# A change to a kernel

A Trainium2 kernel in raw Bass. Each change is traced through the code before it is run; then its result is given, and at the end why.

## The inputs

The reference program's inputs, by name, type and shape:

~~~text
x: float32 [4, 128, 512]
ctx_1024: float32 [4, 2048, 512]
_lenS2: int32 [4]
L0_xattn_Wq: float32 [512, 1024]
L0_xattn_Wk: float32 [512, 1024]
L0_xattn_Wv: float32 [512, 1024]
L0_xattn_Wo: float32 [1024, 512]
L0_xattn_q_norm_w: float32 [64]
L0_xattn_k_norm_w: float32 [64]
L0_attn_w_qkv: float32 [512, 3, 16, 64]
L0_attn_b_qkv: float32 [3, 16, 64]
L0_attn_w_out: float32 [16, 64, 512]
L0_attn_b_out: float32 [512]
L0_ffn_w_gate: float32 [1536, 512]
L0_ffn_w_up: float32 [1536, 512]
L0_ffn_w_down: float32 [512, 1536]
~~~

## The kernel

This version passes the check below. Parts that the changes do not touch are left out, as marked.

~~~python
from contextlib import ExitStack
import concourse.bass as bass
from concourse import mybir
F32 = mybir.dt.float32
F32R = mybir.dt.float32r
F16 = mybir.dt.float16
BF16 = mybir.dt.bfloat16
I32 = mybir.dt.int32
ALU = mybir.AluOpType
ACT = mybir.ActivationFunctionType
AX_X = mybir.AxisListType.X
ABSMAX = bass.bass_isa.ReduceOp.absmax
P = 128
B = 4
D = 512
KD = D // P
S = 2048
HEADS, HD = 16, 64
E = HEADS * HD
HH = 8
HALVES = HEADS // HH
CHUNK = 512
TILES = CHUNK // P
CHUNKS = S // CHUNK
UNITS = HALVES * B
GROUPS = HEADS // 2
PROJS = B * GROUPS * CHUNKS
PARTS = 2 * PROJS
SCORE_LAG, EXP_LAG, PV_LAG = 7, 15, 18
CTX_RAWS, KTS, VS, PROBS, PTS, QS = 4, 3, 11, 10, 3, 3
PIECES = 3 * 12
WGROUP = 4
W_FIRST, W_EVERY, W_BATCH = 2, 3, PIECES // B
# ... lines 34 to 36 left out
S_FIRST, S_EVERY, S_BATCH = 5, 4, 14
# ... lines 38 to 48 stand in the diff
KF = FF // P
# ... lines 50 to 52 left out
C_UP, W_UP = 256.0, 8192.0
CW = 1.0 / (C_UP * W_UP)
Q_UP, K_UP, V_UP, P_UP = 32.0, 1024.0, 16.0, 4096.0
W2_UP = 16.0
# ... lines 57 to 60 left out
NEG = -1e30
LOWEST = -3e38
def wait(eng, semaphore, value):
    if not isinstance(value, int) or value > 0:
        eng.wait_ge(semaphore, value)
# ... lines 66 to 84 stand in the diff
        resid = sb("resid", [P, B, D], F32)
        q_kept = nc.dram_tensor("q_kept", [B, HALVES, P, 2, HH // 2, P], F16, kind="Internal").ap()
        w_kept = nc.dram_tensor("w_kept", [PIECES, P, 2 * D], F16, kind="Internal").ap()
        ident = sb("ident", [P, P], F32)
        ident16 = sb("ident16", [P, P], F16)
# ... lines 90 to 95 stand in the diff
        arena = sb("arena", [P, 8 * KD * E], F16)
        wkv_hi, wkv_lo = (arena[:, 8192 * i:8192 * (i + 1)].rearrange("p (k g n) -> p k g n", k=KD, g=GROUPS)
# ... lines 98 to 102 left out
        wt = [w_qkv_at[:, j // 8, j // 2 % 4, j % 2 * E:(j % 2 + 1) * E] if j < 16 else w_qkv_at[:, (j - 16) // 4, j % 4, 2 * E:3 * E]
              for j in range(2 * KF)]
        products = [t.bitcast(F32) for t in wt[:KF]]
        wt = [t.rearrange("p (a i) -> p a i", i=P) for t in wt]
# ... lines 107 to 109 left out
        wt_in = sems(whole, " ".join(f"wt_in{i}" for i in range(PIECES // WGROUP)))
        with ExitStack() as attn:
            ot = sb("ot", [P, B, 2, GROUPS, P], F16, attn)
            o_parts = [sb(f"o_parts{i}", [P, 2, P], F16, attn) for i in range(2)]
# ... lines 114 to 119 stand in the diff
        feed_forward(nc, sems, sb, bank, locals(), out)
def project(nc, to, x_hi, x_lo, w_hi, w_lo, between=None):
    n = len(x_hi)
    for k in range(n):
        if between:
            between(k)
        nc.tensor.matmul(to, x_hi[k], w_hi[k], start=(k == 0), stop=False)
        nc.tensor.matmul(to, x_hi[k], w_lo[k], start=False, stop=False)
# ... lines 128 to 134 stand in the diff
            g[n] for n in ("resid", "ot", "xt", "wo_at", "w_qkv_at", "side_kept", "side_in", "ot_in", "xt_in", "o_parts", "bqk"))
# ... lines 136 to 138 left out
        ident, ident16 = g["ident"], g["ident16"]
# ... lines 140 to 153 left out
        mean_var = sb("ln1_mean_var", [P, B, 2], F32, c)
        rstd = sb("ln1_rstd", [P, B], F32, c)
# ... lines 156 to 162 left out
        v_both = [sb(f"v_both{i}", [P, TILES, 2, 2, VW], F16, c) for i in range(VS)]
        v_hi, v_lo = ([v[:, :, :, part, :] for v in v_both] for part in range(2))
        probs = [sb(f"probs{i}", [P, CHUNK], F32, c) for i in range(PROBS)]
        p_parts = [sb(f"p_parts{i}", [P, 2, CHUNK], F16, c) for i in range(PTS)]
# ... lines 167 to 173 stand in the diff
        left = sb("left", [P, B, CHUNKS], F32, c)
# ... lines 175 to 181 left out
        w_turned = [sb(f"ffn_turned{i}", [P, 2 * KD, P], F16, c) for i in range(2)]
        w_top, w_sc, w_inv = (sb(n, [P, NB], F32, c) for n in ("w_top", "w_sc", "w_inv"))
# ... lines 184 to 193 stand in the diff
        q_out = sems(c, "q_out0")[0]
        rec_done, oh_done, ol_done, op_done, r_done, stat, agg, v_eps, rs, xn_done, xh_done, xl_done = sems(
# ... lines 196 to 200 left out
        side_hi_done, side_lo_done = sems(c, "side_hi_done side_lo_done")
        q_in = sems(c, " ".join(f"q_in{i}" for i in range(QS)))
        w_in = sems(c, "ffn_in0 ffn_in1")
        w_kept_done = sems(c, "w_kept0 w_kept1")
# ... lines 205 to 213 stand in the diff
            c, "k_sq_done k_ms_done k_rinv_done k_n_done k_hi_done k_lo_done")
        kt_in = sems(c, "kt_in0 kt_in1")
        pt_in = sems(c, " ".join(f"pt_in{i}" for i in range(PTS)))
        v_hi_done, v_lo_done = sems(c, "v_hi_done v_lo_done")
        s_done, s_max_done, head_max_done, neg_max_done = sems(c, "s_done s_max_done head_max_done neg_max_done")
        p_done, p_hi_done, p_lo_done, pv_done, sum_done, o_done = sems(c, "p_done p_hi_done p_lo_done pv_done o_sum_done o_done")
# ... lines 220 to 225 left out
        def v_of(d):
            return pair[d % 2][:, :, 2 * HD:4 * HD].rearrange("p t (h e) -> p t h e", h=2)
# ... lines 228 to 405 left out
        def _(pool):
# ... lines 407 to 409 left out
            def x_root(b):
                pool.wait_ge(agg0, b + 1)
                nc.gpsimd.tensor_scalar(var_eps0[:, b:b + 1], mean_var0[:, b, 1:2], LN_EPS, None, ALU.add).then_inc(v_eps0, 1)
                pool.wait_ge(v_eps0, b + 1)
                nc.gpsimd.tensor_tensor(rstd0[:, b:b + 1], var_eps0[:, b:b + 1], half_neg[:, 0:1], ALU.pow).then_inc(rs0, 1)
# ... lines 415 to 421 stand in the diff
                nc.gpsimd.memset(v_hi[i][:, :, :, HD:VW], 1.0).then_inc(ready, 1)
                nc.gpsimd.memset(v_lo[i][:, :, :, HD:VW], 0.0).then_inc(ready, 1)
# ... lines 424 to 426 left out
            nc.gpsimd.memset(ident16[:, :], 0.0).then_inc(consts, 1)
            pool.wait_ge(consts, 4)
            for t in (ident, ident16):
# ... lines 430 to 435 stand in the diff
                if (n := part(EXP_LAG + 1, slot)) is not None:
# ... lines 437 to 586 left out
        def _(dve):
# ... lines 588 to 609 left out
            for slot in range(-1, LAST):
# ... lines 611 to 649 left out
                if slot % 2 == 0:
                    if 0 <= d < PROJS:
                        dve.wait_ge(k_sq_done, d + 1)
# ... lines 653 to 667 stand in the diff
# ... lines 668 to 740 left out
        def _(pe):
            def values(slot):
                if (n := part(PV_LAG, slot)) is not None:
                    u, h, k = n // 8, n % 2, n % 8 // 2
                    at = CHUNKS * u + k
                    if n < PE_TURNS:
                        pe.wait_ge(pt_in[n % PTS], 16 * (n // PTS + 1))
                    else:
# ... lines 749 to 763 stand in the diff
# ... lines 764 to 825 left out
                for b in range(len(OUT_FIRST)):
# ... lines 827 to 836 left out
                    for k in range(first, first + 2):
                        hi, lo = (ot[:, b, i, k, :] for i in range(2))
                        nc.tensor.matmul(bank[b][:, :], hi, wo_at[:, 0, k, :], start=(k == 0), stop=False)
                        nc.tensor.matmul(bank[b][:, :], hi, wo_at[:, 1, k, :], start=False, stop=False)
                        mm = nc.tensor.matmul(bank[b][:, :], lo, wo_at[:, 0, k, :], start=False, stop=(k == GROUPS - 1))
# ... lines 842 to 848 stand in the diff
        side_in, side_kept, ot_in, xt_in, wt_in = (g[n] for n in ("side_in", "side_kept", "ot_in", "xt_in", "wt_in"))
        HALF, TURNED = 2 * P, 11
        last_o, last_rec, last_parts = g["o_n"][1], g["o_rec"][1], g["o_parts"][1]
        last_new = bank[7][:, 0:4 * VW].rearrange("p (h a v) -> p h v a", h=2, a=2)
        NORMS = [("out", 2), ("out", 3)] + [("again", b) for b in range(B)]
        RING = ([("qk", 0, i) for i in range(7)] + [("out", 3)] + [("qk", 0, i) for i in range(7, 16)]
                + [("v", 0, n) for n in range(2)] + [("qk", 1, i) for i in range(16)]
                + [("v", b, n) for b in range(1, 4) for n in range(2)] + [("again", b) for b in range(4)])
# ... lines 857 to 863 stand in the diff
        v_hi, v_lo = (sb(n, [P, B, HEADS, VW], F16, c) for n in ("att_v_hi", "att_v_lo"))
        last_sum = sb("att_last_sum", [P, 2, VW], F32, c)
        probs = [sb(f"att_probs{i}", [P, 4, P], F32, c) for i in range(4)]
# ... lines 867 to 869 left out
        o_parts = [sb(f"att_o_parts{i}", [P, 2, D], F16, c) for i in range(2)]
# ... lines 871 to 877 stand in the diff
        b_out = sb("b_out_rows", [P, D], F32, c)
# ... lines 879 to 889 stand in the diff
        pt_in = sems(c, " ".join(f"att_pt_in{i}" for i in range(3)))
        ots_in = sems(c, "ots_in0 ots_in1")
        s_done, max_done, neg_done, exp_done, ph_done, pl_done, pv_done = sems(
            c, "att_s att_max_done att_neg att_exp att_ph att_pl att_pv")
        rec_done, o_done, oh_done, ol_done = sems(c, "att_rec_done att_o att_oh att_ol")
        stat, agg, v_eps, rs, xn_done, xh_done, xl_done, top_done = sems(
            c, "att_stat att_agg att_v_eps att_rs att_xn_done att_xh att_xl att_top")
        pv = bank_pair(g["pair"][0])
        SCALE = 1.0 / (W2_UP * W2_UP * 8.0)
        block = c.enter_context(nc.Block())
        def bank_of(key):
            return bank[RING_BANKS[at[key]]]
        def score_bank(j):
            return bank[2 + 2 * (j % 2) + j // 2]
        @block.sync
        def _(sp):
            for i in range(2):
                sp.dma_start(bv_row[i], g["b_qkv"][2 * E + D * i:2 * E + D * (i + 1)].partition_broadcast(P)).then_inc(bv_in, 16)
# ... lines 908 to 943 left out
            sp.wait_ge(ring_done, at["v", 3, 1] + 1)
# ... lines 945 to 964 stand in the diff
                pool.wait_ge(agg, m + 1)
                nc.gpsimd.tensor_scalar(var_eps[:, m:m + 1], mean_var[:, m, 1:2], LN_EPS, None, ALU.add).then_inc(v_eps, 1)
                pool.wait_ge(v_eps, m + 1)
                nc.gpsimd.tensor_tensor(rstd[:, m:m + 1], var_eps[:, m:m + 1], half_neg[:, 0:1], ALU.pow).then_inc(rs, 1)
# ... lines 969 to 980 left out
            nc.gpsimd.tensor_tensor(last_parts[:, 1, :], last_o[:, :, :].rearrange("p h e -> p (h e)"), last_parts[:, 0, :],
                                    ALU.subtract).then_inc(last_lo_done, 1)
            root(0)
# ... lines 984 to 989 stand in the diff
# ... lines 990 to 992 left out
            for n in range(8, 16):
                p_low(n)
                if n in (9, 10, 12, 14, 15):
# ... lines 996 to 1004 stand in the diff
            def placed(key):
                if at[key] == 1:
                    pe.wait_ge(last_o_done, 1)
                wait(pe, ring_free, bank_free[at[key]])
                return bank_of(key)
            def queries_keys(half, i):
# ... lines 1011 to 1022 left out
                mm.then_inc(ring_done, 1)
            def values(b, n):
# ... lines 1025 to 1032 stand in the diff
                for k in range(KD):
                    x_hi, x_lo = (xt[:, a, k, s] for a in range(2))
                    nc.tensor.matmul(to[:, :], x_hi, w[:, 0, k, cols], start=False, stop=False)
# ... lines 1036 to 1044 stand in the diff
                    mm = nc.tensor.matmul(to[:, :], lo, weights[:, 0, k, :], start=False, stop=(k == GROUPS - 1))
                mm.then_inc(ring_done, 1)
            def out(b):
                for i in range(2):
# ... lines 1049 to 1059 stand in the diff
                    pe.wait_ge(agg, 1)
                s = slice(b * P, (b + 1) * P)
                for i in range(GROUPS):
# ... lines 1063 to 1076 stand in the diff
                b, j = n // 4, n % 4
                pe.wait_ge(pt_in[n % 3], 16 * (n // 3 + 1))
                if j % 2 == 0:
                    pe.wait_ge(ring_free, max(EARLY, at["v", b, j // 2] + 1))
                    wait(pe, o_done, n // 2)
                for i in range(4):
                    h = 8 * (j // 2) + 2 * i + j % 2
                    hi, lo, to = pt[n % TURNED][:, i, :], pt[n % TURNED][:, 4 + i, :], pv[:, j % 2, i, :]
                    nc.tensor.matmul(to, hi, v_hi[:, b, h, :], start=True, stop=False)
                    nc.tensor.matmul(to, hi, v_lo[:, b, h, :], start=False, stop=False)
# ... lines 1087 to 1093 stand in the diff
            def busy(times):
                pe.wait_ge(o_done, 2 * B)
                for i in range(times):
                    nc.tensor.matmul(bank[0][:, :], ident16[:, :], ident16[:, :].unsqueeze(1).to_broadcast([P, 4, P]), start=True,
                                     stop=True)
            for i in range(16):
                if i == 7:
                    out(3)
# ... lines 1102 to 1128 left out
            valued(11)
# ... lines 1130 to 1146 stand in the diff
            def high_qk(half, i):
                key, s = ("qk", half, i), slice(half * HALF, (half + 1) * HALF)
# ... lines 1149 to 1155 left out
            def x_high(m):
                act.wait_ge(xn_done, m + 1)
                act.wait_ge(xt_in[m], 16)
# ... lines 1159 to 1167 stand in the diff
                nc.scalar.activation(p_parts[n % 3][:, 0, :], probs[n % 4][:, :, :].rearrange("p h k -> p (h k)"),
                                     ACT.Copy).then_inc(ph_done, 1)
# ... lines 1170 to 1177 left out
            for i in range(16):
# ... lines 1179 to 1181 left out
                if i == 4:
                    act.wait_ge(bv_in, 32)
                    for h in range(2):
# ... lines 1185 to 1191 stand in the diff
            powers(1)
# ... lines 1193 to 1219 left out
        def _(dve):
# ... lines 1221 to 1230 left out
            def summed(key):
                b, m = key[1], NORMS.index(key)
                dve.wait_ge(ring_done, at[key] + 1)
                if key[0] == "again":
                    dve.wait_ge(b_added, b + 1)
                nc.vector.scalar_tensor_tensor(resid[:, b, :], bank_of(key)[:, :], 1.0 / (V_UP * W2_UP), resid[:, b, :], ALU.mult,
                                               ALU.add).then_inc(ring_free, 1)
                dve.wait_ge(ring_free, at[key] + 1)
                nc.vector.bn_stats(stats[:, m, :], resid[:, b, :]).then_inc(stat, 1)
                dve.wait_ge(stat, m + 1)
                nc.vector.bn_aggr(mean_var[:, m, :], stats[:, m, :]).then_inc(agg, 1)
            def normed(key):
                b, m = key[1], NORMS.index(key)
                dve.wait_ge(rs, m + 1)
                to = xn[m][:, :] if key[0] == "out" else xn2[:, b, :]
                if key == ("again", 0):
                    dve.wait_ge(ring_done, at["v", 3, 1] + 1)
                nc.vector.tensor_scalar(to, resid[:, b, :], mean_var[:, m, 0:1], rstd[:, m:m + 1], ALU.subtract,
                                        ALU.mult).then_inc(xn_done, 1)
                if key[0] == "again":
# ... lines 1251 to 1262 stand in the diff
            def divided(n):
                dve.wait_ge(pv_done, 2 * n + 2)
                wait(dve, o_done, n - 1)
                nc.vector.reciprocal(rec[n % 2][:, :, :], pv[:, :, :, HD]).then_inc(rec_done, 1)
                dve.wait_ge(rec_done, n + 1)
                wait(dve, ol_done, n - 1)
                nc.vector.tensor_tensor(o_n[n % 2][:, :, :].rearrange("p (h a) e -> p a h e", a=2), pv[:, :, :, 0:HD],
                                        rec[n % 2][:, :, :].unsqueeze(3).to_broadcast([P, 2, 4, HD]), ALU.mult).then_inc(o_done, 1)
# ... lines 1271 to 1315 left out
            maxed(12)
# ... lines 1317 to 1344 stand in the diff
    SIGN = -2 ** 31
# ... lines 1346 to 1352 stand in the diff
        up_i, gate_i = (sb(n, [P, KF, B * P], I16, c) for n in ("up_i", "gate_i"))
        xi = up_i
        x_hi, x_lo = (sb(n, [P, KD, B * P], F16, c) for n in ("ffn_x_hi", "ffn_x_lo"))
        sig = [sb(f"sig{i}", [P, B * P], F32, c) for i in range(2)]
        sig_i = [sb(f"sig_i{i}", [P, B * P], U16, c) for i in range(2)]
# ... lines 1358 to 1365 stand in the diff
        mine_done, spread_done, one_done, last_top_done, last_kept = sems(c, "mine_done spread_done one_done f_last_top f_last_kept")
        scale_done, inv_done, raw_done, tq_done, both_done, ysc_done = sems(
            c, "f_scale_done f_inv_done f_raw_done tq_done both_done ysc_done")
        xi_act, xi_dve, xh_done, x_done = sems(c, "xi_act xi_dve f_xh x_done")
# ... lines 1370 to 1376 left out
        ring = (bank[6], bank[7], bank[2], bank[3])
# ... lines 1378 to 1396 left out
        def _(pe):
            def top_spread(i):
                pe.wait_ge(mine_done, i + 1)
                nc.tensor.matmul(spread[:, 0:P], mine[:, i:i + 1].to_broadcast([P, P]), ident[:, :], start=True,
                                 stop=True).then_inc(spread_done, 1)
            def between(m, k):
                if (m, k) == (KF, 3):
                    top_spread(GATE)
                if (m, k) == (2 * KF - 2, 2):
                    top_spread(ACTED)
# ... lines 1407 to 1415 stand in the diff
                pe.wait_ge(xh_done, k + 1)
# ... lines 1417 to 1455 left out
        def _(act):
            def kept(m):
                act.wait_ge(y_done, m + 1)
                nc.scalar.activation((gate_raw, up_raw)[m // KF][:, m % KF, :], ring[m % 4][:, :], ACT.Copy,
# ... lines 1460 to 1468 stand in the diff
            gate_int(0)
# ... lines 1470 to 1505 left out
        def _(dve):
            def scaled(i, times):
                dve.wait_ge(spread_done, i + 1)
                nc.vector.tensor_reduce(one[:, i:i + 1], spread[:, 0:P], AX_X, ALU.max).then_inc(one_done, 1)
                dve.wait_ge(one_done, i + 1)
                nc.vector.tensor_scalar(scale[:, i:i + 1], one[:, i:i + 1], times, MIN_SCALE, ALU.mult, ALU.max).then_inc(scale_done, 1)
                dve.wait_ge(scale_done, i + 1)
                nc.vector.reciprocal(inv[:, i:i + 1], scale[:, i:i + 1]).then_inc(inv_done, 1)
                dve.wait_ge(inv_done, i + 1)
            def raw_inverse(i, times):
# ... lines 1516 to 1524 stand in the diff
                else:
                    dve.wait_ge(xi_act, k)
# ... lines 1527 to 1533 stand in the diff
            for m in range(KF):
                top_of_raw(m)
            dve.wait_ge(tops_done, KF)
# ... lines 1537 to 1543 stand in the diff
                                               ALU.mult, ALU.mult).then_inc(act_done, 1)
# ... lines 1545 to 1560 left out
            nc.vector.tensor_scalar(tops[:, 1, KF - 1:KF], last_top[:, :], 1.0 / W_UP, None, ALU.mult).then_inc(tops_done, 1)
# ... lines 1562 to 1568 stand in the diff
            dve.wait_ge(raw_done, 3)
# ... lines 1570 to 1639 left out
~~~

## The check

Each version is built for the chip and then run in the instruction-level simulator with its race detector on. The run must end, and the outputs must be finite and agree with the reference within bounds. A version can fail by a data race, a semaphore race, a deadlock, NaN or inf, wrong values, a read of memory that it has not written, or a refusal by the build. The simulator fills memory that was never written with NaN and refuses most reads of bytes that still belong to an earlier tile.

## Change 1, to the kernel above

~~~diff
--- before.py
+++ after.py
@@ -38,11 +38,13 @@
 X_AT = (-1, 11, 15, 19)
 Q_LOAD = 5
 BQK_AT = 52
+FREE_AT = 120
 X0_AT = (2, 4, 5)
 Q_AT = {2: (0, 0), 18: (1, 0), 22: (2, 0), 26: (3, 0), 31: (0, 1), 35: (1, 1), 39: (2, 1), 43: (3, 1)}
 Q_UNITS = list(Q_AT.values())
 OUT_FIRST, NORM_AT, WO_FIRST = (257, 261, 265), (261, 265), 249
 MIN_SCALE = 1e-12
+QMAX = 32767.0
 ROUND = 1.5 * 2.0 ** 23
 VW = HD + 1
 FF = 1536
@@ -66,19 +68,19 @@
 def program(nc, x, ctx_t, lens, wq, wk, wv, wo, q_norm, k_norm, w_qkv, b_qkv, w_out, b_out,
             w_gate, w_up, w_down, out):
     with ExitStack() as whole:
-        of_stage = [None, []]
+        held = {}
         def sb(name, shape, dt, ctx=whole):
             return ctx.enter_context(nc.sbuf_tensor(name, shape, dt))
-        def sems(ctx, names):
+        def sems(ctx, names, early=False):
             handles = [nc.alloc_semaphore(n) for n in names.split()]
-            if ctx is not of_stage[0]:
-                of_stage[:] = [ctx, []]
-                def give_back(held=of_stage[1]):
-                    nc.clear_and_free_semaphores(held)
-                    nc.all_engine_barrier()
-                ctx.callback(give_back)
-            of_stage[1].extend(handles)
+            held.setdefault((id(ctx), early), []).extend(handles)
             return handles
+        def give_back(ctx, early=False):
+            nc.clear_and_free_semaphores(held.pop((id(ctx), early)))
+        def give_all_back():
+            nc.clear_and_free_semaphores([h for handles in held.values() for h in handles])
+            nc.all_engine_barrier()
+        whole.callback(give_all_back)
         pair = [whole.enter_context(nc.psum_tensor(f"pair{i}", [P, 4, 256], F32)) for i in range(2)]
         bank = [pair[i // 2][:, 2 * (i % 2):2 * (i % 2) + 2, :].rearrange("p a n -> p (a n)") for i in range(4)]
         bank += [whole.enter_context(nc.psum_tensor(f"bank{i}", [P, 512], F32)) for i in range(4, 8)]
@@ -90,6 +92,7 @@
         half_neg = sb("half_neg", [P, 64], F32)
         side_kept = nc.dram_tensor("side_kept", [SIDES, P, 2 * D], F16, kind="Internal").ap()
         x_tops, bqk = sb("x_tops", [P, B], F32), sb("bqk", [P, HEADS], F32)
+        x_scale, x_inv = sb("x_scale", [P, 1], F32), sb("x_inv", [P, 1], F32)
         raws = sb("raws", [P, CTX_RAWS * D], F32)
         ctx_raw = [raws[:, i * D:(i + 1) * D].rearrange("p (k s) -> p k s", k=KD) for i in range(CTX_RAWS)]
         xt = raws[:, :].bitcast(F16).rearrange("p (a k s) -> p a k s", a=2, k=KD)
@@ -114,6 +117,7 @@
             o_rec = [sb(f"o_rec{i}", [P, 2], F32, attn) for i in range(2)]
             o_n = [sb(f"o_n{i}", [P, 2, HD], F32, attn) for i in range(2)]
             row_parts = [sb(f"row_parts{i}", [P, 2, D], F16, attn) for i in range(2)]
+            stages = [ExitStack(), ExitStack()]
             cross_attention(nc, sems, sb, bank, locals())
             self_attention(nc, sems, sb, bank, locals())
         wd = sb("wd", [P, KF // KD, 2, KD, KD, P], F16)
@@ -128,7 +132,7 @@
         mm = nc.tensor.matmul(to, x_lo[k], w_hi[k], start=False, stop=(k == n - 1))
     return mm
 def cross_attention(nc, sems, sb, bank, g):
-    with ExitStack() as c:
+    with g["stages"][0] as c:
         half_neg, wkv_hi, wkv_lo, ctx_raw, ctx_hi, ctx_lo = (
             g[n] for n in ("half_neg", "wkv_hi", "wkv_lo", "ctx_raw", "ctx_hi", "ctx_lo"))
         resid, ot, xt, wo_at, w_qkv_at, side_kept, side_in, ot_in, xt_in, o_parts, bqk = (
@@ -167,7 +171,6 @@
         pt = [sb(f"pt{i}", [P, 2 * TILES, P], F16, c) for i in range(PTS)]
         key_no = sb("key_no", [P, CHUNK], F32, c)
         mask = sb("mask", [P, CHUNKS, CHUNK], F32, c)
-        zeros = sb("zeros", [P, 4 * VW], F16, c)
         o_sum = [sb(f"o_sum{i}", [P, 2, VW], F32, c) for i in range(2)]
         lens_i = sb("lens_i", [P, B], I32, c)
         lens_f = sb("lens_f", [P, B], F32, c)
@@ -184,10 +187,12 @@
         w_up = [sb(f"w_up{i}", [P, NB], F32, c) for i in range(2)]
         xn = [w_raw[i][:, :, :].rearrange("p a i -> p (a i)") for i in range(2)]
         xn_parts = w_parts
-        x_in = sems(c, " ".join(f"x_in{i}" for i in range(B)))
-        xt0_in = sems(c, " ".join(f"xt0_in{i}" for i in range(B)))
-        consts, norm_in, norm_done, stat0, agg0, v_eps0, rs0, x0_done, xh0_done, xl0_done = sems(
-            c, "consts norm_in norm_done ln0_stat ln0_agg ln0_v_eps ln0_rs x0_done xh0_done xl0_done")
+        x_in = sems(c, " ".join(f"x_in{i}" for i in range(B)), True)
+        xt0_in = sems(c, " ".join(f"xt0_in{i}" for i in range(B)), True)
+        norm_in, norm_done, stat0, agg0, v_eps0, rs0, x0_done, xh0_done, xl0_done = sems(
+            c, "norm_in norm_done ln0_stat ln0_agg ln0_v_eps ln0_rs x0_done xh0_done xl0_done", True)
+        first_in = sems(c, " ".join(f"first_in{i}" for i in range(PROBS)), True)
+        consts = sems(c, "consts")[0]
         qp_done, q_sq_done, q_ss_done, q_ms_done, q_rinv_done, q_rw_done, q_w_done, q_hi_done, q_lo_done = sems(
             c, "qp_done q_sq_done q_ss_done q_ms_done q_rinv_done q_rw_done q_w_done q_hi_done q_lo_done")
         q_turned_in = sems(c, "q_turned_in")[0]
@@ -205,9 +210,7 @@
         w_turned_in = sems(c, "w_turned0 w_turned1")
         w_top_done, w_sc_done, w_inv_done, w_up_done, w_div_done, w_int_done, w_deq_done, w_hi_done, w_lo_done = sems(
             c, "w_top_done w_sc_done w_inv_done w_up_done w_div_done w_int_done w_deq_done w_hi_done w_lo_done")
-        zero_done = sems(c, "zero_done")[0]
         ctx_in = sems(c, " ".join(f"ctx_in{i}" for i in range(CTX_RAWS)))
-        first_in = sems(c, " ".join(f"first_in{i}" for i in range(PROBS)))
         lens_in, ready, lens_done, left_done, mask_done = sems(c, "lens_in ready lens_done left_done mask_done")
         item_hi_done, item_lo_done, proj_done = sems(c, "item_hi_done item_lo_done proj_done")
         k_sq_done, k_ms_done, k_rinv_done, k_n_done, k_hi_done, k_lo_done = sems(
@@ -415,7 +418,6 @@
             def x_low(b):
                 pool.wait_ge(xh0_done, b + 1)
                 nc.gpsimd.tensor_tensor(x_parts[:, 1, :], x_rows[:, :], x_parts[:, 0, :], ALU.subtract).then_inc(xl0_done, 1)
-            nc.gpsimd.memset(zeros[:, :], 0.0).then_inc(zero_done, 1)
             nc.gpsimd.iota(key_no[:, :], [[1, CHUNK]], base=0, channel_multiplier=0,
                            allow_small_or_imprecise_dtypes=True).then_inc(ready, 1)
             for i in range(VS):
@@ -430,6 +432,10 @@
                 nc.gpsimd.affine_select(out=t[:, :], in_=t[:, :], compare_op=ALU.not_equal, fill=1.0, base=0,
                                         pattern=[[-1, P]], channel_multiplier=1).then_inc(consts, 1)
             for slot in range(LAST):
+                if slot == FREE_AT:
+                    pool.wait_ge(pv_done, FREE_AT - PV_LAG - 8)
+                    pool.wait_ge(side_hi_done, 4)
+                    g["give_back"](c, True)
                 if slot == BQK_AT + 8:
                     pool.wait_ge(bqk_in[0], 32)
                     nc.gpsimd.tensor_scalar(bqk[:, :], bqk[:, :], W2_UP, None, ALU.mult).then_inc(bqk_in[1], 1)
@@ -653,15 +659,15 @@
                         wait(dve, k_rinv_done, d - 1)
                         nc.vector.tensor_reduce(k_ms[d % 2][:, :], k_sq[:, :, :, :].rearrange("p t h e -> p (t h) e"), AX_X,
                                                 ALU.add).then_inc(k_ms_done, 1)
+                        dve.wait_ge(v_hi_done, d + 1)
+                        nc.vector.scalar_tensor_tensor(v_lo[d % VS][:, :, :, 0:HD], v_of(d), V_UP * CW,
+                                                       v_hi[d % VS][:, :, :, 0:HD], ALU.mult, ALU.subtract).then_inc(v_lo_done, 1)
                 if slot % 2 == 1 and 0 <= d < PROJS:
-                    dve.wait_ge(v_hi_done, d + 1)
                     dve.wait_ge(k_rinv_done, d + 1)
                     wait(dve, k_lo_done, d)
                     nc.vector.tensor_tensor(k_n[:, :, :, :], k_of(d),
                                             k_rinv[d % 2][:, :].rearrange("p (t h) -> p t h", h=2).unsqueeze(3).to_broadcast(
                                                 [P, TILES, 2, HD]), ALU.mult).then_inc(k_n_done, 1)
-                    nc.vector.scalar_tensor_tensor(v_lo[d % VS][:, :, :, 0:HD], v_of(d), V_UP * CW,
-                                                   v_hi[d % VS][:, :, :, 0:HD], ALU.mult, ALU.subtract).then_inc(v_lo_done, 1)
                 for i, item in enumerate(split(slot)):
                     item_low(item)
                     if slot == -1 and i == X0_AT[0]:
@@ -749,15 +755,12 @@
                         pe.wait_ge(pt_copied, n - PE_TURNS + 1)
                     pe.wait_ge(v_lo_done, at + 1)
                     if n % 8 == 0:
-                        if n == 0:
-                            pe.wait_ge(zero_done, 1)
                         wait(pe, sum_done, u)
-                        nc.tensor.matmul(bank[7][:, 0:4 * VW], zeros[:, 0:P], zeros[:, :], start=True, stop=False)
                     to = o_new[:, h, :, :]
                     for t in range(TILES):
                         hi, lo = pt[n % PTS][:, t, :], pt[n % PTS][:, TILES + t, :]
-                        nc.tensor.matmul(to[:, 0, :], lo, v_hi[at % VS][:, t, h, :], start=False, stop=False)
-                        mm = nc.tensor.matmul(to, hi, v_both[at % VS][:, t, h, :, :], start=False,
+                        nc.tensor.matmul(to, hi, v_both[at % VS][:, t, h, :, :], start=(n % 8 == 0 and t == 0), stop=False)
+                        mm = nc.tensor.matmul(to[:, 0, :], lo, v_hi[at % VS][:, t, h, :], start=False,
                                               stop=(n % 8 == 7 and t == TILES - 1))
                     mm.then_inc(pv_done, 1)
             for slot in range(LAST):
@@ -842,7 +845,7 @@
                     if first + 2 == GROUPS:
                         mm.then_inc(op_done, 1)
 def self_attention(nc, sems, sb, bank, g):
-    with ExitStack() as c:
+    with g["stages"][1] as c:
         resid, half_neg, x_tops, bqk, ident, ident16 = (
             g[n] for n in ("resid", "half_neg", "x_tops", "bqk", "ident", "ident16"))
         xt, ot, w, w_out_at, raws = (g[n] for n in ("xt", "ot", "w_qkv_at", "wo_at", "raws"))
@@ -857,7 +860,7 @@
         at = {key: n for n, key in enumerate(RING)}
         split_no = {key: sum(k[0] in ("qk", "v") for k in RING[:n + 1]) for n, key in enumerate(RING)}
         EARLY = at["qk", 1, 15] + 1
-        RING_BANKS = [(6, 7, 0, 1)[n % 4] if n < EARLY else 6 + n % 2 for n in range(len(RING))]
+        RING_BANKS = [(6, 7, 0, 1)[n % 4] if n < EARLY else 6 + (n + 1) % 2 for n in range(len(RING))]
         bank_free = [max([m + 1 for m in range(n) if RING_BANKS[m] == RING_BANKS[n]], default=0) for n in range(len(RING))]
         xn2 = raws[:, :].rearrange("p (b n) -> p b n", b=B)
         qk_hi, qk_lo = (sb(n, [P, HEADS, B * P], F16, c) for n in ("qk_hi", "qk_lo"))
@@ -871,7 +874,7 @@
         ots = [ot[:, i, :, :, :] for i in range(B)]
         xn = [sb(f"att_xn{i}", [P, D], F32, c) for i in range(2)]
         xn_parts = g["row_parts"]
-        less, beyond = sb("less", [P, P], BF16, c), sb("beyond", [P, 4, P], BF16, c)
+        causal = sb("causal", [P, P], F32, c)
         two_rows = sb("two_rows", [P, P], F16, c)
         bv_row = [t[:, :, :].rearrange("p h e -> p (h e)") for t in o_n]
         bv_parts = sb("bv_parts", [P, E], F16, c)
@@ -879,11 +882,17 @@
         q_max, neg_max = ([sb(f"{n}{i}", [P, 4], F32, c) for i in range(2)] for n in ("att_max", "att_neg_max"))
         rec = [sb(f"att_rec{i}", [P, 2, 4], F32, c) for i in range(2)]
         stats = sb("att_stats", [P, len(NORMS), 6], F32, c)
+        last_stats = sb("att_last_stats", [P, 2, 6], F32, c)
+        centred = sb("att_centred", [P, D], F32, c)
+        centred_top, tops_before, x_one = (sb(n, [P, 1], F32, c) for n in ("att_centred_top", "att_tops_before", "x_one"))
+        x_scale, x_inv = g["x_scale"], g["x_inv"]
         mean_var = sb("att_mean_var", [P, len(NORMS), 2], F32, c)
         rstd, var_eps = (sb(n, [P, len(NORMS)], F32, c) for n in ("att_rstd", "att_var_eps"))
         ring_done, ring_hi, ring_free = sems(c, "ring_done ring_hi ring_free")
         bv_in, b_out_in, bv_hi_done, bv_lo_done, ready, zeroed, b_added, r2_done = sems(
             c, "bv_in b_out_in bv_hi_done bv_lo_done att_ready zeroed b_added att_r2_done")
+        tail_step, x_spread = sems(c, "att_tail_step x_spread")
+        TOPS_BEFORE, CENTRED, CENTRED_TOP, X_TOP, X_ONE, X_SCALE, X_INV = range(1, 8)
         w_out_in = sems(c, "w_out_in0 w_out_in1")
         last_sum_done, last_rec_done, last_o_done, last_hi_done, last_lo_done = sems(
             c, "last_sum_done last_rec_done last_o_done last_hi_done last_lo_done")
@@ -945,20 +954,17 @@
             weights_turned(range(16, 24))
         @block.gpsimd
         def _(pool):
-            nc.gpsimd.memset(less[:, :], 0.0).then_inc(zeroed, 1)
-            nc.gpsimd.memset(beyond[:, :, :], 0.0).then_inc(zeroed, 1)
+            nc.gpsimd.memset(causal[:, :], 0.0).then_inc(zeroed, 1)
             nc.gpsimd.memset(two_rows[:, :], 0.0).then_inc(zeroed, 1)
             nc.gpsimd.memset(v_hi[:, :, :, HD:VW], 1.0).then_inc(ready, 1)
             nc.gpsimd.memset(v_lo[:, :, :, HD:VW], 0.0).then_inc(ready, 1)
-            pool.wait_ge(zeroed, 3)
+            pool.wait_ge(zeroed, 2)
             for i in range(2):
-                pool.wait_ge(zeroed, 3 + i)
+                pool.wait_ge(zeroed, 2 + i)
                 nc.gpsimd.affine_select(out=two_rows[:, :], in_=two_rows[:, :], compare_op=ALU.not_equal, fill=1.0, base=-32 * i,
                                         pattern=[[0, P]], channel_multiplier=1).then_inc(zeroed, 1)
-            nc.gpsimd.affine_select(out=less[:, :], in_=less[:, :], compare_op=ALU.not_equal, fill=-2.0 ** 20, base=0,
+            nc.gpsimd.affine_select(out=causal[:, :], in_=causal[:, :], compare_op=ALU.is_ge, fill=NEG, base=0,
                                     pattern=[[-1, P]], channel_multiplier=1).then_inc(ready, 1)
-            nc.gpsimd.affine_select(out=beyond[:, :, :], in_=beyond[:, :, :], compare_op=ALU.is_ge, fill=2.0 ** 21, base=0,
-                                    pattern=[[0, 4], [-1, P]], channel_multiplier=1).then_inc(ready, 1)
             def bias_added(b):
                 nc.gpsimd.tensor_tensor(resid[:, b, :], resid[:, b, :], b_out[:, :], ALU.add).then_inc(b_added, 1)
             def root(m):
@@ -984,6 +990,7 @@
             x_low(0)
             root(1)
             x_low(1)
+            g["give_back"](g["stages"][0])
             pool.wait_ge(b_out_in, 16)
             for b in range(B):
                 bias_added(b)
@@ -996,9 +1003,8 @@
                     o_low((9, 10, 12, 14, 15).index(n) + 1)
             root(2)
             o_low(6)
-            root(3)
             o_low(7)
-            for m in range(4, 6):
+            for m in range(3, 6):
                 root(m)
         @block.tensor
         def _(pe):
@@ -1025,8 +1031,7 @@
                 if b == 0:
                     pe.wait_ge(side_in[2 + SIDE_COLS.index(4 + n)], 64)
                 if b == 0 and n == 0:
-                    pe.wait_ge(zeroed, 5)
-                    pe.wait_ge(ready, 4)
+                    pe.wait_ge(zeroed, 4)
                     pe.wait_ge(bv_lo_done, 2)
                 to, s, cols = placed(("v", b, n)), slice(b * P, (b + 1) * P), slice(2 * E + n * D, 2 * E + (n + 1) * D)
                 nc.tensor.matmul(to[:, :], two_rows[:, :], bv_parts[:, n * D:(n + 1) * D], start=True, stop=False)
@@ -1036,9 +1041,11 @@
                     nc.tensor.matmul(to[:, :], x_hi, w[:, 1, k, cols], start=False, stop=False)
                     mm = nc.tensor.matmul(to[:, :], x_lo, w[:, 0, k, cols], start=False, stop=(k == KD - 1))
                 mm.then_inc(ring_done, 1)
-            def out_projected(key, parts, weights):
+            def out_projected(key, parts, weights, between=None):
                 to = placed(key)
                 for k in range(GROUPS):
+                    if between and k == GROUPS - 3:
+                        between()
                     hi, lo = parts(k)
                     nc.tensor.matmul(to[:, :], hi, weights[:, 0, k, :], start=(k == 0), stop=False)
                     nc.tensor.matmul(to[:, :], hi, weights[:, 1, k, :], start=False, stop=False)
@@ -1049,11 +1056,23 @@
                     pe.wait_ge(ot_in[i], 16 * GROUPS // 2 * (b + 1))
                     pe.wait_ge(side_in[i], 64)
                 out_projected(("out", b), lambda k: (ot[:, b, 0, k, :], ot[:, b, 1, k, :]), w_out_at)
-            def again(b):
+            def again(b, between=None):
                 for i in range(2):
                     pe.wait_ge(ots_in[i], 16 * (b + 1))
                     pe.wait_ge(w_out_in[i], 64)
-                out_projected(("again", b), lambda k: (ots[b][:, k // 4, k % 4, :], ots[b][:, k // 4, 4 + k % 4, :]), w_out_at)
+                out_projected(("again", b), lambda k: (ots[b][:, k // 4, k % 4, :], ots[b][:, k // 4, 4 + k % 4, :]), w_out_at, between)
+            def again_by_halves(b):
+                for i in range(2):
+                    pe.wait_ge(ots_in[i], 16 * (b + 1))
+                to = placed(("again", b))
+                for side in range(2):
+                    cols = slice(side * HALF, (side + 1) * HALF)
+                    for k in range(GROUPS):
+                        hi, lo = ots[b][:, k // 4, k % 4, :], ots[b][:, k // 4, 4 + k % 4, :]
+                        nc.tensor.matmul(to[:, cols], hi, w_out_at[:, 0, k, cols], start=(k == 0), stop=False)
+                        nc.tensor.matmul(to[:, cols], hi, w_out_at[:, 1, k, cols], start=False, stop=False)
+                        mm = nc.tensor.matmul(to[:, cols], lo, w_out_at[:, 0, k, cols], start=False, stop=(k == GROUPS - 1))
+                    mm.then_inc(ring_done, 1)
             def scored(b):
                 pe.wait_ge(ring_free, at["qk", b // 2, 15] + 1)
                 if b == 0:
@@ -1063,14 +1082,12 @@
                     if i % 4 == 0:
                         for a in range(2):
                             j = 2 * (i // 4) + a
-                            wait(pe, exp_done, 4 * (4 * (b - 1) + j + 1))
-                            nc.tensor.matmul(score_bank(j)[:, :], less[:, :], beyond[:, :, :].rearrange("p h k -> p (h k)"),
-                                             start=True, stop=False)
+                            wait(pe, max_done, 4 * (4 * (b - 1) + j + 1))
                     for q, k in ((qk_hi, qk_hi), (qk_hi, qk_lo), (qk_lo, qk_hi)):
                         for a in range(2):
                             rows = slice(HD * a, HD * (a + 1))
                             mm = nc.tensor.matmul(score_bank(2 * (i // 4) + a)[:, i % 4 * P:(i % 4 + 1) * P], q[rows, 2 * i, s],
-                                                  k[rows, 2 * i + 1, s], start=False, stop=(i % 4 == 3 and q is qk_lo))
+                                                  k[rows, 2 * i + 1, s], start=(q is qk_hi and k is qk_hi), stop=(q is qk_lo))
                     if i % 4 == 3:
                         mm.then_inc(s_done, 1)
             def valued(n):
@@ -1087,7 +1104,7 @@
                     mm = nc.tensor.matmul(to, lo, v_hi[:, b, h, :], start=False, stop=True)
                 mm.then_inc(pv_done, 1)
             def rows_turned(b):
-                pe.wait_ge(exp_done, 16 * B)
+                pe.wait_ge(max_done, 16 * B)
                 pe.wait_ge(xn_done, 2 + b + 1)
                 for k in range(KD):
                     nc.tensor.transpose(bank[2 + k][:, b * P:(b + 1) * P], xn2[:, b, k * P:(k + 1) * P], ident[:, :])
@@ -1130,17 +1147,21 @@
             again(0)
             valued(12)
             valued(13)
-            again(1)
-            valued(14)
-            valued(15)
+            def last_values():
+                valued(14)
+                valued(15)
+            again(1, last_values)
             rows_turned(0)
             again(2)
             rows_turned(1)
-            again(3)
+            again_by_halves(3)
             rows_turned(2)
             busy(5)
-            pe.wait_ge(stat, len(NORMS))
-            busy(6)
+            pe.wait_ge(stat, len(NORMS) + 1)
+            busy(3)
+            pe.wait_ge(tail_step, X_TOP)
+            nc.tensor.matmul(bank[1][:, 0:P], x_tops[:, B - 1:B].to_broadcast([P, P]), ident[:, :], start=True,
+                             stop=True).then_inc(x_spread, 1)
             rows_turned(3)
         @block.scalar
         def _(act):
@@ -1159,9 +1180,8 @@
                 nc.scalar.activation(xn_parts[m][:, 0, :], xn[m][:, :], ACT.Copy).then_inc(xh_done, 1)
             def powers(n):
                 act.wait_ge(neg_done, n + 1)
-                wait(act, pl_done, n - 3)
                 for i in range(4):
-                    nc.scalar.activation(probs[n % 4][:, i, :], score_bank(n % 4)[:, i * P:(i + 1) * P], ACT.Exp, scale=SCALE,
+                    nc.scalar.activation(probs[n % 4][:, i, :], probs[n % 4][:, i, :], ACT.Exp, scale=SCALE,
                                          bias=neg_max[n % 2][:, i:i + 1]).then_inc(exp_done, 1)
                 act.wait_ge(exp_done, 4 * (n + 1))
                 wait(act, pt_in[n % 3], 16 * (n // 3))
@@ -1185,7 +1205,7 @@
                         nc.scalar.activation(bv_parts[:, D * h:D * (h + 1)], bv_row[h], ACT.Copy, scale=W2_UP).then_inc(bv_hi_done, 1)
                 if i == 10:
                     x_high(1)
-            act.wait_ge(ready, 4)
+            act.wait_ge(ready, 2)
             high_v(0, 0)
             powers(0)
             high_v(0, 1)
@@ -1251,12 +1271,45 @@
                     dve.wait_ge(xn_done, m + 1)
                     nc.vector.tensor_reduce(x_tops[:, b:b + 1], xn2[:, b, :], AX_X, ALU.max,
                                             apply_absolute_value=True).then_inc(top_done, 1)
+            def last_norm():
+                b, m, key = B - 1, len(NORMS) - 1, ("again", B - 1)
+                dve.wait_ge(top_done, B - 1)
+                nc.vector.tensor_reduce(tops_before[:, :], x_tops[:, 0:B - 1], AX_X, ALU.max).then_inc(tail_step, 1)
+                dve.wait_ge(b_added, B)
+                for side in range(2):
+                    cols = slice(side * HALF, (side + 1) * HALF)
+                    dve.wait_ge(ring_done, at[key] + 1 + side)
+                    nc.vector.scalar_tensor_tensor(resid[:, b, cols], bank_of(key)[:, cols], 1.0 / (V_UP * W2_UP), resid[:, b, cols],
+                                                   ALU.mult, ALU.add).then_inc(ring_free, 1)
+                    dve.wait_ge(ring_free, at[key] + 1 + side)
+                    nc.vector.bn_stats(last_stats[:, side, :], resid[:, b, cols]).then_inc(stat, 1)
+                dve.wait_ge(stat, m + 2)
+                nc.vector.bn_aggr(mean_var[:, m, :], last_stats[:, :, :]).then_inc(agg, 1)
+                dve.wait_ge(agg, m + 1)
+                nc.vector.tensor_scalar(centred[:, :], resid[:, b, :], mean_var[:, m, 0:1], None, ALU.subtract).then_inc(tail_step, 1)
+                dve.wait_ge(tail_step, CENTRED)
+                nc.vector.tensor_reduce(centred_top[:, :], centred[:, :], AX_X, ALU.max, apply_absolute_value=True).then_inc(tail_step, 1)
+                dve.wait_ge(tail_step, CENTRED_TOP)
+                dve.wait_ge(rs, m + 1)
+                nc.vector.tensor_scalar(x_tops[:, b:b + 1], centred_top[:, :], rstd[:, m:m + 1], tops_before[:, 0:1], ALU.mult,
+                                        ALU.max).then_inc(tail_step, 1)
+                nc.vector.tensor_scalar(xn2[:, b, :], centred[:, :], rstd[:, m:m + 1], None, ALU.mult).then_inc(xn_done, 1)
+                dve.wait_ge(x_spread, 1)
+                nc.vector.tensor_reduce(x_one[:, :], bank[1][:, 0:P], AX_X, ALU.max).then_inc(tail_step, 1)
+                dve.wait_ge(tail_step, X_ONE)
+                nc.vector.tensor_scalar(x_scale[:, :], x_one[:, :], 1.0 / QMAX, MIN_SCALE, ALU.mult, ALU.max).then_inc(tail_step, 1)
+                dve.wait_ge(tail_step, X_SCALE)
+                nc.vector.reciprocal(x_inv[:, :], x_scale[:, :]).then_inc(tail_step, 1)
             def maxed(n):
                 dve.wait_ge(s_done, n // 2 + 1)
                 wait(dve, neg_done, n - 1)
-                nc.vector.tensor_reduce(q_max[n % 2][:, :], score_bank(n % 4)[:, :].rearrange("p (h k) -> p h k", h=4), AX_X,
-                                        ALU.max).then_inc(max_done, 1)
-                dve.wait_ge(max_done, n + 1)
+                wait(dve, pl_done, n - 3)
+                if n == 0:
+                    dve.wait_ge(ready, 3)
+                for i in range(4):
+                    nc.vector.tensor_tensor_reduce(probs[n % 4][:, i, :], score_bank(n % 4)[:, i * P:(i + 1) * P], causal[:, :], 1.0,
+                                                   LOWEST, ALU.add, ALU.max, q_max[n % 2][:, i:i + 1]).then_inc(max_done, 1)
+                dve.wait_ge(max_done, 4 * (n + 1))
                 wait(dve, exp_done, 4 * (n - 1))
                 nc.vector.tensor_scalar(neg_max[n % 2][:, :], q_max[n % 2][:, :], -SCALE, LN_P_UP, ALU.mult,
                                         ALU.add).then_inc(neg_done, 1)
@@ -1317,28 +1370,26 @@
             maxed(13)
             divided(3)
             maxed(14)
+            divided(4)
             low_v(3, 0)
-            divided(4)
             maxed(15)
             low_v(3, 1)
             divided(5)
             summed(("again", 0))
             divided(6)
             normed(("again", 0))
+            divided(7)
             summed(("again", 1))
-            divided(7)
             normed(("again", 1))
             summed(("again", 2))
             normed(("again", 2))
-            summed(("again", 3))
-            normed(("again", 3))
+            last_norm()
 def bank_pair(pair):
     return pair[:, :, :].rearrange("p (a t) n -> p a (t n)", a=2)[:, :, 0:4 * VW].rearrange("p a (h v) -> p a h v", v=VW)
-QMAX = 32767.0
 def feed_forward(nc, sems, sb, bank, g, out):
     I16, U16 = mybir.dt.int16, mybir.dt.uint16
     UNIT = 1.0 / 65536.0
-    X, GATE, ACTED, UP, PRODUCT = range(5)
+    GATE, ACTED, UP, PRODUCT = range(4)
     EARLY, READY = (1, 5), 10
     BARE_TILES = tuple(range(1, KF))
     BARE = {k: i for i, k in enumerate(BARE_TILES)}
@@ -1346,7 +1397,8 @@
     KEPT_BY = (13, 13, 14, 14, 15, 16, 16, 17, 17, 18, 19, 19)
     TOPS_BY = (KF, KF, KF, KF, KF + 1, KF + 1, KF + 1, KF + 1, KF + 2, KF + 2, KF + 2, KF + 2)
     with ExitStack() as c:
-        resid, ident, ident16, x_tops, wt, wd, wt_in, products = (g[n] for n in ("resid", "ident", "ident16", "x_tops", "wt", "wd", "wt_in", "products"))
+        resid, ident, ident16, x_scale, x_inv, wt, wd, wt_in, products = (
+            g[n] for n in ("resid", "ident", "ident16", "x_scale", "x_inv", "wt", "wd", "wt_in", "products"))
         y = g["raws"][:, :].rearrange("p (b n) -> p b n", b=B)
         up_raw = sb("up_raw", [P, KF, B * P], F32, c)
         gate_raw = sb("gate_raw", [P, KF, B * P], F32, c)
@@ -1358,8 +1410,8 @@
         o_hi = [sb(f"o_hi{i}", [P, B * P], F16, c) for i in range(3)]
         o_lo = [sb(f"o_lo{i}", [P, B * P], F16, c) for i in range(3)]
         tops = sb("tops", [P, 4, KF], F32, c)
-        mine, tq, scale, inv, raw_inv = (sb(n, [P, 5], F32, c) for n in ("mine", "top_q", "f_scale", "f_inv", "f_raw_inv"))
-        one = sb("one", [P, 5], F32, c)
+        mine, tq, scale, inv, raw_inv = (sb(n, [P, 4], F32, c) for n in ("mine", "top_q", "f_scale", "f_inv", "f_raw_inv"))
+        one = sb("one", [P, 4], F32, c)
         last_top = sb("last_top", [P, 1], F32, c)
         y_scale = sb("y_scale", [P, 1], F32, c)
         both = sb("both", [P, 1], F32, c)
@@ -1407,9 +1459,6 @@
             def busy(to, times):
                 for i in range(times):
                     nc.tensor.matmul(to[:, :], ident16[:, :], ident16[:, :].unsqueeze(1).to_broadcast([P, 4, P]), start=True, stop=True)
-            top_spread(X)
-            busy(ring[0], 4)
-            pe.wait_ge(inv_done, X + 1)
             busy(ring[0], 4)
             pe.wait_ge(wt_in[0], 16 * WGROUP)
             for k in range(KD):
@@ -1460,9 +1509,8 @@
                                      scale=1.0 / W_UP).then_inc(kept_done, 1)
             def gate_int(k):
                 nc.scalar.activation(gate_i[:, k, :], gate_raw[:, k, :], ACT.Copy, scale=raw_inv[:, GATE:GATE + 1]).then_inc(gate_done, 1)
-            act.wait_ge(inv_done, X + 1)
             for k in range(1, KD):
-                nc.scalar.activation(xi[:, k, :], bank[2 + k][:, :], ACT.Copy, scale=inv[:, X:X + 1]).then_inc(xi_act, 1)
+                nc.scalar.activation(xi[:, k, :], bank[2 + k][:, :], ACT.Copy, scale=x_inv[:, 0:1]).then_inc(xi_act, 1)
             for m in range(KF + 1):
                 kept(m)
             act.wait_ge(raw_done, 1)
@@ -1516,9 +1564,7 @@
                 nc.vector.tensor_scalar(raw_inv[:, i:i + 1], inv[:, i:i + 1], times, None, ALU.mult).then_inc(raw_done, 1)
             def top(to, src, done):
                 nc.vector.tensor_reduce(to, src, AX_X, ALU.max, apply_absolute_value=True).then_inc(done, 1)
-            nc.vector.tensor_reduce(mine[:, X:X + 1], x_tops[:, :], AX_X, ALU.max).then_inc(mine_done, 1)
-            scaled(X, 1.0 / QMAX)
-            nc.vector.tensor_scalar(xi[:, 0, :], bank[2][:, :], inv[:, X:X + 1], None, ALU.mult).then_inc(xi_dve, 1)
+            nc.vector.tensor_scalar(xi[:, 0, :], bank[2][:, :], x_inv[:, :], None, ALU.mult).then_inc(xi_dve, 1)
             for k in range(KD):
                 if k == 0:
                     dve.wait_ge(xi_dve, 1)
@@ -1527,7 +1573,7 @@
                 nc.vector.tensor_copy(x_hi[:, k, :], xi[:, k, :]).then_inc(xh_done, 1)
                 dve.wait_ge(xh_done, k + 1)
                 nc.vector.tensor_tensor(x_lo[:, k, :], xi[:, k, :], x_hi[:, k, :], ALU.subtract).then_inc(x_done, 1)
-            nc.vector.tensor_scalar(tq[:, 0:1], scale[:, X:X + 1], 1.0 / QMAX, None, ALU.mult).then_inc(tq_done, 1)
+            nc.vector.tensor_scalar(tq[:, 0:1], x_scale[:, :], 1.0 / QMAX, None, ALU.mult).then_inc(tq_done, 1)
             def top_of_raw(m):
                 dve.wait_ge(kept_done, m + 1)
                 top(tops[:, m // KF, m % KF:m % KF + 1], (gate_raw, up_raw)[m // KF][:, m % KF, :], tops_done)
@@ -1537,7 +1583,7 @@
             nc.vector.tensor_reduce(mine[:, GATE:GATE + 1], tops[:, 0, :], AX_X, ALU.max).then_inc(mine_done, 1)
             dve.wait_ge(tq_done, 1)
             scaled(GATE, tq[:, 0:1])
-            raw_inverse(GATE, scale[:, X:X + 1])
+            raw_inverse(GATE, x_scale[:, :])
             for k in range(KF):
                 dve.wait_ge(sigi_done, k + 1)
                 nc.vector.scalar_tensor_tensor(gate_raw[:, k, :], gate_i[:, k, :], scale[:, GATE:GATE + 1], sig_i[k % 2][:, :],
@@ -1562,7 +1608,7 @@
             dve.wait_ge(tops_done, 2 * KF)
             nc.vector.tensor_reduce(mine[:, UP:UP + 1], tops[:, 1, :], AX_X, ALU.max).then_inc(mine_done, 1)
             scaled(UP, tq[:, 0:1])
-            raw_inverse(UP, scale[:, X:X + 1])
+            raw_inverse(UP, x_scale[:, :])
             nc.vector.tensor_scalar(both[:, :], scale[:, ACTED:ACTED + 1], scale[:, UP:UP + 1], None, ALU.mult).then_inc(both_done, 1)
             dve.wait_ge(both_done, 1)
             nc.vector.tensor_scalar(tq[:, 1:2], both[:, :], 1.0 / QMAX, None, ALU.mult).then_inc(tq_done, 1)
~~~

### Trace

1. Hunks in order.
- Constants: `FREE_AT = 120`, `QMAX` moved up.
- `sems`/`held`/`give_back`: semaphores kept per (stack, early); the per-stage clear and `all_engine_barrier` go.
- `x_scale`, `x_inv` [P,1] F32; `stages`.
- Stage 0: `zeros`, `zero_done` removed; `x_in`, `xt0_in`, `norm_*`, ln0 set, `first_in` made early; Pool clears them at slot 120.
- DVE: `v_lo` moved from odd to even slot, before `k_n`.
- PE `values`: bank 7 opened by the first `v_both` matmul.
- Stage 1: late `RING_BANKS` flipped; `less`/`beyond` become `causal`; Pool frees stage 0; `zeroed`/`ready` counts; `again(1)` takes `last_values`; `again_by_halves(3)`; score flags; `max_done` waits; exp in place in `probs`; `last_norm`; `maxed` by `tensor_tensor_reduce`; `divided(4)`, `divided(7)` and `root(3)` moved.
- `feed_forward`: index X gone, arrays 5 to 4, `x_inv`/`x_scale` used directly.

2. Semaphore release. `with g["stages"][0] as c` gives the same object, so `(id(c), True)` and `(id(stages[0]), False)` are the keys popped. Can anything still wait on an early one at slot 120? Pool waits `pv_done >= 94` and `side_hi_done >= 4`. X0_AT is 2, 4, 5 and Q_AT ends at 43, far earlier, and PV 94 needs DVE's `v_lo`, ACT's exp and the pt loads. The individual waiters are left out; nothing printed shows a late one. The stage 0 remainder is cleared in the next Block. The old code cleared straight after the Block closed and before its barrier, so it already relied on the Block's end to join the engines. The same join orders `x_inv` and banks 2-5 into `feed_forward`.

3. Bank 7 in `values`. At n=0, h=0, t=0 the matmul with `start=True` covers `to` for both a and clears the bits of the whole bank. `to[:, 0, :]` then adds. At n=1, h=1 the first matmul has `start=False` on clear bits and overwrites. By the Trainium skill's PSUM page such disjoint columns are sound with one first flag. `wait(pe, sum_done, u)` stays. Closed.

4. `v_lo` earlier. Even slot: `dve.wait_ge(v_hi_done, d + 1)` then `v_lo`; odd slot: `k_n` reads `k_of(d)`. The old odd slot waited `v_hi_done` before `k_n`, so `v_hi` never needed `k_n(d)`. Whether ACT needs DVE work between the two slots, and whether PE's reuse of `pair[d % 2]` waits on `k_n_done` or only on `v_lo_done`, lies in left-out lines. Open, not decided.

5. Masks. `zeroed`: memsets give 2, two selects give 4; PE waits 4. `ready`: v_hi 1, v_lo 2, `causal` 3. ACT waits 2, DVE waits 3 in `maxed(0)`. PE lost its `ready` wait but reads `v_hi` only after `ring_free` from `low_v`, which follows ACT's `high_v` and its `ready` 2. `causal` keeps 0 for p >= k and -1e30 elsewhere; the exp gives 0. One input is PSUM, one SBUF, output SBUF: legal on VectorE.

6. Scores. For each i and a, hi·hi starts, hi·lo adds, lo·hi stops, in one 128-column block; the next block's start clears bits of finished blocks only. PE before batch b waits `max_done >= 4 * (4 * (b - 1) + j + 1)`, the four reductions of that bank. `rows_turned` waits 64 = 16 × 4. `probs[n % 4]` is rewritten after `pl_done >= n - 3`, which covers n - 4. Closed.

7. Deadlock by reordering. RING indices: ("v",1,0) is 35, ("v",3,1) is 40, again 0..3 are 41..44. Banks: 40→7, 41→6, 42→7, 43→6, 44→7. `again(1)` needs `ring_free` 41, given by `low_v(3, 1)`, before `divided(7)`. `valued(14)` inside it needs `o_done` 7, given by `divided(6)`. `divided(7)` needs `valued(15)`, issued at k=5 of `again(1)`, before its increment; `summed(("again", 1))` comes after. `root(3)` after `o_low(7)` needs `divided(7)`, which precedes `normed(("again", 1))`. `maxed(15)` needs `p_low(11)`, behind `o_low(2)`, which needs `divided(2)`, earlier. No cycle in the printed lines.

8. `last_norm` counts. `stat` 5 + 2 = 7 = `len(NORMS) + 1`; `agg` 6; `xn_done` 6 for `rows_turned(3)`. `tail_step` runs 1..7 on DVE; PE waits 4, then increments `x_spread`, which DVE awaits. `x_tops[:, 3]` = max(centred_top·rstd, tops_before), so its spread gives the maximum of all. Bank 1 is free, since `busy` waited `o_done` 8. Closed.

9. `again_by_halves(3)` against `last_norm`: both use bank 7. PE finishes 24 matmuls into `to[:, 0:256]`, does `mm.then_inc(ring_done, 1)` (45), and goes straight to 24 matmuls into `to[:, 256:512]` with no wait between. DVE does `dve.wait_ge(ring_done, at[key] + 1 + side)`, 45 for side 0, then reads `bank_of(key)[:, 0:256]`. Are bytes shared? No. Is the bank shared? Yes: 512 fp32 are exactly one 2 KiB bank, on all 128 partitions. Does anything hold PE back? No wait stands between the sides. Does anything hold DVE back until 46? `b_added` and `top_done` are early; only 45 is required.

10. The Trainium skill's PSUM page says that a TensorE write and a VectorE access to one bank and quadrant at once collide, disjoint columns included, with an error and wrong data for the reader. Side 1's stream runs some microseconds, and DVE's read begins when side 0 ends, so the two overlap on the normal schedule. Elsewhere the printed code keeps a bank to one engine: `divided` waits both `valued` halves, `summed` waits the whole group, score banks are handed over by `max_done`. Side 1's own start clears bits only, so the numbers of side 0 are not lost by it.

11. `feed_forward`: GATE 0, ACTED 1, UP 2, PRODUCT 3 agree with arrays of 4 and with `i + 1` waits; `raw_done` counts are unchanged. Stage 1 grows by about 1.3 KiB per partition; a total cannot be formed.

12. Weighing: the one fault followed to its end is step 9, an unordered PE write and DVE read of bank 7, met on the ordinary schedule. Step 4's unseen `pair` wait is a possible earlier race of the same kind. If bank sharing with disjoint columns goes unflagged, the rest appears to hold. The forecast is a data race through a PSUM bank conflict.

Verdict before the run: it fails with a data race (chance of passing: 38 in 100).

### Result

The version failed with a data race.

~~~text
PsumBankConflict: PSUM bank conflict (core 0): DVE READ(bank7) and the earlier PE WRITE(bank7) both use PSUM bank 7, partitions 0-31, and nothing orders them: the earlier instruction is PE instruction #10280 and engine DVE is only synchronized with PE instructions through #10256.
Prior Instruction I-22378 :  PE Matmult out=[dt.float32@bank7_set+256:[[512, 128], [1, 256]]] in=[dt.float16@arena_set+32000:[[32768, 128], [1, 256]], dt.float16@ot_set+8064:[[8192, 128], [1, 128]]] start_tensor_calc=False stop_tensor_calc=True tile_size=(128, 128) tile_position=(0, 0)  update:S[ring_done]++1
Current Instruction I-22987 : DVE TensorScalarPtr wait:S[ring_done]>=45 out=[dt.float32@resid_set+1536:[[2048, 128], [1, 256]]] in=[dt.float32@bank7_set:[[512, 128], [1, 256]], 0.00390625, dt.float32@resid_set+1536:[[2048, 128], [1, 256]]] op0=AluOpType.mult reverse0=False op1=AluOpType.add reverse1=False apply_transpose=False is_tensor_scalar_addr=False is_scalar_tensor_tensor=True is_tensor_tensor_scan=False negate_second_output=False  update:S[ring_free]++1
~~~

## Trying a fix

Step 9 found it: PE #10280 ends side 1 in `again_by_halves(3)` and DVE, released at `ring_done` 45, knows PE only through #10256, side 0's last of 24. Each half needs its own bank; bank 1 is idle once `divided(7)` has read it.

~~~diff
--- before.py
+++ after.py
@@ -1065,6 +1065,9 @@
                 for i in range(2):
                     pe.wait_ge(ots_in[i], 16 * (b + 1))
-                to = placed(("again", b))
+                halves = (placed(("again", b)), bank[1])
                 for side in range(2):
+                    to = halves[side]
+                    if side == 1:
+                        pe.wait_ge(o_done, 2 * B)
                     cols = slice(side * HALF, (side + 1) * HALF)
                     for k in range(GROUPS):
@@ -1280,5 +1283,5 @@
                     cols = slice(side * HALF, (side + 1) * HALF)
                     dve.wait_ge(ring_done, at[key] + 1 + side)
-                    nc.vector.scalar_tensor_tensor(resid[:, b, cols], bank_of(key)[:, cols], 1.0 / (V_UP * W2_UP), resid[:, b, cols],
+                    nc.vector.scalar_tensor_tensor(resid[:, b, cols], (bank_of(key), bank[1])[side][:, cols], 1.0 / (V_UP * W2_UP), resid[:, b, cols],
                                                    ALU.mult, ALU.add).then_inc(ring_free, 1)
                     dve.wait_ge(ring_free, at[key] + 1 + side)
~~~

Side 1 now fills bank 1 while DVE reads bank 7. `o_done` 8 orders the last `pv` reads before it and is already due before `summed(("again", 1))`, so no cycle appears. The later spread into bank 1 waits `tail_step` 4, behind DVE's side 1 read. Counts and space stay. The risk left is a fault hidden in the tail, in `feed_forward` or in left-out lines; a pass is likelier. Chance of passing: 80 in 100.

The patched version passed the check.

The pass confirms that the patched version orders or separates every access that the race detector checks; it was not run on a chip. The patch cures the fault and keeps both the split and its overlap, at the price of one wait on `o_done` before side 1. "Each half needs its own bank" is too strong: DVE waiting for `ring_done` 46 before side 0 would also order the pair, but would give up the overlap.

## Why change 1 failed

The deciding rule is the Trainium skill's PSUM page: TensorE and VectorE may not use one bank and quadrant at once, disjoint columns included. The checker reports such a pair whenever nothing orders the two accesses, whether or not they overlap in time. Before the change `summed(("again", 3))` waited for the group's single increment, after its last matmul.

A chip run would be harmed if the two accesses overlap in time: the page measured the collision error on every execute with overlapping streams, and colliding readers mostly got wrong data.

The trace in hindsight. Step 9 decided it, with step 10 supplying the rule. Steps 10 and 12 go too far where they put the overlap on the normal schedule: no printed line gives that timing, and the message reports a missing order, not an observed overlap. Steps 3, 6, 7 and 8 hold. The recounts agree: RING indices 40 to 44 on banks 7, 6, 7, 6, 7; `stat` 5 + 2 = 7; `max_done` 64; 120 - 18 - 8 = 94; growth 512 + 48 + 2048 + 12 - 1280 = 1340 bytes.

Steps 2 and 4 rested on left-out waits, and step 5 on the unseen bodies of `high_v` and `low_v`. The patched version keeps those places, so its pass settles the early clear, the earlier `v_lo` and the `pair` doubt for the simulator. The second possible race of step 12 did not occur there.

To carry over. When a matmul group is split so that VectorE reads the first columns while TensorE still writes the rest, check whether both parts share a PSUM bank and quadrant; if they do, give each part its own bank or order the read against the later writes, since disjoint columns do not separate them. Check too that filler matmuls use another bank or are ordered against the read.
